# A change to a kernel

A Trainium2 kernel in Tile for eight cores. Each change is traced through the code before it is run; then its result is given, and at the end why.

## The inputs

From the reference program:

~~~python
kernel_name = 'mk_seq_postln_d1_jaxref_r4_dea2df'
~~~

The reference program's inputs, by name, type and shape, before any split over the cores:

~~~text
L0_attn_x: bfloat16 [4, 1024, 256]
L0_attn_norm1_w: bfloat16 [256]
L0_attn_Wx: bfloat16 [256, 256]
L0_attn_Wy: bfloat16 [256, 256]
L0_attn_conv_w: bfloat16 [4, 256]
L0_attn_conv_b: bfloat16 [256]
L0_attn_Wi: bfloat16 [256, 256]
L0_attn_Wa: bfloat16 [256, 256]
L0_attn_lam: bfloat16 [256]
L0_attn_Wo: bfloat16 [256, 256]
L0_attn_norm2_w: bfloat16 [256]
L0_attn_Wg: bfloat16 [256, 1024]
L0_attn_Wu: bfloat16 [256, 1024]
L0_attn_Wd: bfloat16 [1024, 256]
L0_ffn_W1: bfloat16 [256, 1024]
L0_ffn_b1: bfloat16 [1024]
L0_ffn_W2: bfloat16 [1024, 256]
L0_ffn_b2: bfloat16 [256]
~~~

## The kernel

This version passes the check below.

~~~python
import concourse.bass as bass
import concourse.tile as tile
from concourse import mybir
from concourse.libnrt import PhysicalAddress, get_dma_mask_from_physical, logical_to_physical_core_id
from concourse.masks import make_identity
F32 = mybir.dt.float32
BF = mybir.dt.bfloat16
ALU = mybir.AluOpType
ACT = mybir.ActivationFunctionType
AX = mybir.AxisListType
ENG = mybir.EngineType
EPS_RMS = 1e-6
EPS_LN = 1e-5
NWARM = 9
GROUPS = [list(range(8))]
def input_shard_spec():
    return {"L0_attn_x": (("core_a", "core_b"), None, None)}
class K:
    pass
def kernel(tc, ins, outs):
    nc = tc.nc
    with (
        tc.tile_pool(name="cst", bufs=1) as cst,
        tc.tile_pool(name="sb", bufs=2) as sb,
        tc.tile_pool(name="ps", bufs=1, space=bass.MemoryType.PSUM) as ps,
    ):
        recv = [cst.tile([128, 8, 6], F32, name=f"recv{c}") for c in range(2)]
        outg = [cst.tile([128, 8, 256], BF, name=f"outg{t}") for t in range(4)]
        with tc.collective(
            replica_groups=GROUPS,
            shared_outs=[r[:] for r in recv] + [o[:] for o in outg],
            sems=8,
        ) as cc:
            with tc.manual_schedule(engines={ENG.PE, ENG.Activation, ENG.Pool, ENG.SP, ENG.DVE}):
                body(tc, nc, ins, outs, cst, sb, ps, cc, recv, outg)
def body(tc, nc, ins, outs, cst, sb, ps, cc, recv, outg):
    V, S, G, T = nc.vector, nc.scalar, nc.gpsimd, nc.tensor
    out = outs[0]
    x = ins["L0_attn_x"]
    xh = cst.tile([36, 2, 256], BF, name="xh")
    V.memset(xh[:].bitcast(F32), 0.0)
    zero = cst.tile([128, 512], BF, name="zero")
    V.memset(zero[:].bitcast(F32), 0.0)
    xall = cst.tile([128, 8, 256], BF, name="xall")
    xv = x[0].rearrange("(n p) d -> p n d", p=128)
    nc.sync.dma_start(out=xall[:, 0:4, :], in_=xv[:, 0:4, :])
    veca = cst.tile([14, 128], BF, name="veca")
    vecb = cst.tile([10, 128], BF, name="vecb")
    def load_vec(eng, t, r0, nm):
        eng.dma_start(out=t, in_=ins[nm].rearrange("(k p) -> k p", p=128))
    S.preload_act_table(ACT.Sqrt)
    G.dma_start(out=veca[6:14, :], in_=ins["L0_attn_conv_w"].rearrange("t (k p) -> (t k) p", p=128))
    xseg = x[0].rearrange("(s r) d -> s r d", r=256)
    nc.sync.dma_start(out=xh[32:36, :, :], in_=x[0].rearrange("(s r) d -> r s d", r=256)[252:256, 1:3, :])
    nc.sync.dma_start(out=xh[0:4, 1, :], in_=xseg[0, 252:256, :])
    nc.sync.dma_start(out=xall[:, 4:8, :], in_=xv[:, 4:8, :])
    load_vec(nc.sync, veca[0:2, :], 0, "L0_attn_norm1_w")
    load_vec(nc.sync, veca[4:6, :], 0, "L0_attn_lam")
    load_vec(nc.sync, veca[2:4, :], 0, "L0_attn_conv_b")
    W = {}
    def load_w(key, name):
        w = ins[name]
        t = cst.tile([128, w.shape[0] // 128, w.shape[1]], BF, name="w_" + key)
        nc.sync.dma_start(out=t[:], in_=w.rearrange("(k p) n -> p k n", p=128))
        W[key] = t
    load_w("x", "L0_attn_Wx")
    load_w("y", "L0_attn_Wy")
    load_w("a", "L0_attn_Wa")
    load_w("i", "L0_attn_Wi")
    load_w("o", "L0_attn_Wo")
    load_w("g", "L0_attn_Wg")
    load_w("u", "L0_attn_Wu")
    load_vec(nc.sync, vecb[0:2, :], 0, "L0_attn_norm2_w")
    load_vec(nc.sync, vecb[2:10, :], 0, "L0_ffn_b1")
    b2bc = cst.tile([128, 256], BF, name="b2bc")
    nc.sync.dma_start(out=b2bc[:], in_=ins["L0_ffn_b2"].rearrange("(o n) -> o n", o=1).broadcast_to([128, 256]))
    load_w("d", "L0_attn_Wd")
    load_w("1", "L0_ffn_W1")
    load_w("2", "L0_ffn_W2")
    nhalf = cst.tile([128, 2], F32, name="nhalf")
    V.memset(nhalf[:], -0.5)
    epsr = cst.tile([128, 1], F32, name="epsr")
    V.memset(epsr[:], EPS_RMS)
    epsl = cst.tile([128, 1], F32, name="epsl")
    V.memset(epsl[:], EPS_LN)
    ms1 = [cst.tile([128, 3], F32, name=f"ms1{c}") for c in range(2)]
    V.memset(ms1[0][:], 1.0)
    hsel = cst.tile([128, 2], F32, name="hsel")
    V.memset(hsel[:, 0:1], 0.0)
    V.memset(hsel[:, 1:2], 1.0)
    ident = cst.tile([128, 128], BF, name="ident")
    make_identity(nc, ident[:])
    pidV = nc.vector.partition_id()
    pidS = nc.scalar.partition_id()
    half = pidV % 2
    pair = pidV // 2
    halfS = pidS % 2
    hf = cst.tile([128, 1], F32, name="hf")
    V.tensor_copy(out=hf[:], in_=hsel[:, bass.ds(half, 1)])
    def mm_tile(nm, shape=(128, 2, 256)):
        return ps.tile(list(shape), F32, name=nm, tag="mm", bufs=4)
    def tok_tile(nm):
        return ps.tile([128, 2, 256], F32, name=nm, tag="tok", bufs=2)
    def tp_tile(nm, w=256):
        return [ps.tile([128, w], BF, name=nm, tag="tp", bufs=2) for _ in range(2)]
    wtile = [tok_tile("warm")]
    def warm(n, w=512):
        for i in range(n):
            T.matmul(wtile[0][:].rearrange("p a b -> p (a b)")[:, 0:w], lhsT=zero[:, 0:128], rhs=zero[:, 0:w], start=True, stop=True)
    warm(8)
    C = [K(), K()]
    for c in range(2):
        C[c].xt = [xall[:, bass.ds(half * 2 + (4 * c + n), 1), :].rearrange("p a b -> p (a b)") for n in range(2)]
        C[c].xtS = [xall[:, bass.ds(halfS * 2 + (4 * c + n), 1), :].rearrange("p a b -> p (a b)") for n in range(2)]
    def stats(c):
        k = C[c]
        junk = sb.tile([128, 2, 256], BF, name="junk")
        if c == 0:
            V.tensor_tensor_reduce(out=junk[:, 0, :], in0=k.xt[0], in1=k.xt[0], scale=1.0 / 256, scalar=0.0,
                                   op0=ALU.mult, op1=ALU.add, accum_out=ms1[c][:, 0:1])
            junkh = sb.tile([36, 256], BF, name="junkh")
            S.activation(out=junkh[:], in_=xhS, func=ACT.Square, scale=1.0 / 16, accum_out=ms1[c][0:36, 2:3])
            S.activation(out=junk[:, 1, :], in_=k.xtS[1], func=ACT.Square, scale=1.0 / 16, accum_out=ms1[c][:, 1:2])
        else:
            for n in range(2):
                S.activation(out=junk[:, n, :], in_=k.xtS[n], func=ACT.Square, scale=1.0 / 16, accum_out=ms1[c][:, n : n + 1])
    xhS = xh[:, bass.ds(halfS, 1), :].rearrange("p a b -> p (a b)")
    xnh = cst.tile([36, 256], BF, name="xnh")
    def sqrt1_of(c):
        k = C[c]
        w = 3 - c
        k.sd = sb.tile([128, 3], F32, name="sd")
        S.activation(out=k.sd[:, 0:w], in_=ms1[c][:, 0:w], func=ACT.Sqrt, bias=epsr[:])
    def rstd1(c):
        k = C[c]
        w = 3 - c
        if c == 0:
            sqrt1_of(0)
        sd = k.sd
        k.r1 = sb.tile([128, 3], F32, name="rs1")
        V.reciprocal(out=k.r1[:, 0:w], in_=sd[:, 0:w])
        k.xn = sb.tile([128, 2, 256], BF, name="xn")
        if c == 0:
            S.activation(out=xnh[:], in_=xhS, func=ACT.Copy, scale=k.r1[0:36, 2:3])
        for n in range(2):
            V.tensor_scalar(out=k.xn[:, n, :], in0=k.xt[n], scalar1=k.r1[:, n : n + 1], scalar2=None, op0=ALU.mult)
    def tp1(c):
        k = C[c]
        k.tp = tp_tile("tp1", 260)
        b = 32 * c
        for kk in range(2):
            fs = slice(kk * 128, kk * 128 + 128)
            for n in range(2):
                T.transpose(k.tp[kk][:, 4 + n * 128 : 4 + n * 128 + 128], k.xn[:, n, fs], ident[:])
            T.transpose(k.tp[kk][:, 0:4], xnh[b : b + 4, fs], ident[b : b + 4, b : b + 4])
    def vecs_a():
        vf = cst.tile([128, 14], F32, name="vfa")
        vps = ps.tile([128, 14], BF, name="vpsa", tag="tp", bufs=2)
        T.transpose(vps[:], veca[:], ident[0:14, 0:14])
        return vf, vps
    def tT(c):
        k = C[c]
        k.tT = sb.tile([128, 2, 260], BF, name="tT")
        for kk in range(2):
            V.tensor_scalar(out=k.tT[:, kk, :], in0=k.tp[kk][:], scalar1=n1w[:, kk : kk + 1], scalar2=None, op0=ALU.mult)
    def wx(c):
        k = C[c]
        k.xps = []
        for e in range(2):
            p = mm_tile("xps", (128, 260))
            for kk in range(2):
                T.matmul(p[:], lhsT=W["x"][:, kk, e * 128 : e * 128 + 128], rhs=k.tT[:, kk, :], start=kk == 0, stop=kk == 1)
            k.xps.append(p)
    def xb(c):
        k = C[c]
        k.xb = sb.tile([128, 2, 260], BF, name="xb")
        V.tensor_copy(out=k.xb[:, 0, :], in_=k.xps[0][:])
        V.tensor_copy(out=k.xb[:, 1, :], in_=k.xps[1][:])
    def conv(c):
        k = C[c]
        k.cps = []
        for e in range(2):
            p = mm_tile("cps", (128, 256))
            for t in range(4):
                T.matmul(p[:], lhsT=dg[:, e, t, :], rhs=k.xb[:, e, t + 1 : t + 257], start=t == 0, stop=t == 3)
            k.cps.append(p)
    def proj(w, rhs, nm, alloc=None):
        p = (alloc or mm_tile)(nm)
        for e in range(2):
            for kk in range(2):
                T.matmul(p[:, e, :], lhsT=W[w][:, kk, e * 128 : e * 128 + 128], rhs=rhs(kk), start=kk == 0, stop=kk == 1)
        return p
    main = slice(4, 260)
    def y_mm(c):
        k = C[c]
        k.yp = proj("y", lambda kk: k.tT[:, kk, main], "yp", tok_tile if c == 0 else mm_tile)
    def xc_(c, es=(0, 1)):
        k = C[c]
        if 0 in es:
            k.xc = sb.tile([128, 2, 256], BF, name="xc")
        for e in es:
            V.tensor_scalar(out=k.xc[:, e, :], in0=k.cps[e][:], scalar1=cb[:, e : e + 1], scalar2=None, op0=ALU.add)
    def zr_mm(c):
        k = C[c]
        k.zr = []
        for e in range(2):
            p = mm_tile("zr", (128, 256))
            for kk in range(2):
                T.matmul(p[:], lhsT=W["a"][:, kk, e * 128 : e * 128 + 128], rhs=k.xc[:, kk, :], start=kk == 0, stop=kk == 1)
            k.zr.append(p)
    def zi_mm(c):
        k = C[c]
        k.zi = proj("i", lambda kk: k.xc[:, kk, :], "zi")
    def y_evac0():
        k = C[0]
        k.y = sb.tile([128, 2, 256], BF, name="y")
        V.tensor_copy(out=k.y[:], in_=k.yp[:])
        y2 = sb.tile([128, 2, 256], BF, name="y2")
        G.tensor_tensor(out=y2[:], in0=k.y[:], in1=k.y[:], op=ALU.mult)
        G.tensor_scalar(out=y2[:], in0=y2[:], scalar1=0.044715, scalar2=1.0, op0=ALU.mult, op1=ALU.add)
        k.q = sb.tile([128, 2, 256], BF, name="q")
        G.tensor_tensor(out=k.q[:], in0=y2[:], in1=k.y[:], op=ALU.mult)
    def act_tr(c):
        k = C[c]
        k.tr = sb.tile([128, 2, 256], F32, name="tr")
        k.ti = sb.tile([128, 2, 256], BF, name="ti")
        k.a = sb.tile([128, 2, 256], F32, name="a")
        k.sm = sb.tile([128, 2], F32, name="sm")
        for e in range(2):
            if c == 0:
                S.activation(out=k.tr[:, e, :], in_=k.zr[e][:], func=ACT.Tanh, scale=0.5)
            else:
                S.activation(out=k.tr[:, e, :], in_=k.zr[e][:], func=ACT.Tanh, scale=0.5, accum_out=k.sm[:, e : e + 1])
    def act_a(c, e):
        k = C[c]
        S.activation(out=k.a[:, e, :], in_=k.tr[:, e, :], func=ACT.Exp, scale=sp4[:, e : e + 1], bias=sp4[:, e : e + 1])
    def act_ti(c):
        k = C[c]
        S.activation(out=k.ti[:], in_=k.zi[:], func=ACT.Tanh, scale=0.5)
    def parg1():
        k = C[1]
        k.parg = sb.tile([128, 2], F32, name="parg")
        V.scalar_tensor_tensor(out=k.parg[:], in0=k.sm[:], scalar=256.0, in1=sp4[:], op0=ALU.add, op1=ALU.mult)
    def pexp1():
        S.activation(out=C[1].snd[:, 4:6], in_=C[1].parg[:], func=ACT.Exp)
    def m_sq(c, e, eng=None):
        k = C[c]
        if e == 0:
            k.m = sb.tile([128, 2, 256], F32, name="m")
        if eng is not None:
            eng.tensor_tensor(out=k.m[:, e, :], in0=k.a[:, e, :], in1=k.a[:, e, :], op=ALU.mult)
        else:
            V.scalar_tensor_tensor(out=k.m[:, e, :], in0=k.a[:, e, :], scalar=1.0, in1=k.a[:, e, :], op0=ALU.mult, op1=ALU.mult)
    def m_fix(c):
        k = C[c]
        V.tensor_scalar(out=k.m[:], in0=k.m[:], scalar1=1.0, scalar2=-1e-12, op0=ALU.subtract, op1=ALU.min)
    def dve_u(c):
        k = C[c]
        k.u = sb.tile([128, 2, 256], BF, name="u")
        V.scalar_tensor_tensor(out=k.u[:], in0=k.ti[:], scalar=1.0, in1=k.xc[:], op0=ALU.add, op1=ALU.mult)
    def act_sqrt(c):
        k = C[c]
        k.s = sb.tile([128, 2, 256], BF, name="s")
        for e in range(2):
            S.activation(out=k.s[:, e, :], in_=k.m[:, e, :], func=ACT.Sqrt, scale=-0.25)
    def scan_(c):
        k = C[c]
        k.b = sb.tile([128, 2, 256], BF, name="b")
        k.hl = sb.tile([128, 2, 256], F32, name="hl")
        for e in range(2):
            V.tensor_tensor(out=k.b[:, e, :], in0=k.s[:, e, :], in1=k.u[:, e, :], op=ALU.mult)
        for e in range(2):
            V.tensor_tensor_scan(out=k.hl[:, e, :], data0=k.a[:, e, :], data1=k.b[:, e, :], initial=0.0, op0=ALU.mult, op1=ALU.add)
        V.tensor_copy(out=k.snd[:, 0:2], in_=k.hl[:, :, 255])
        inc = cc.remote_dma_broadcast_einops(recv[c][:], k.snd[:], remote_sem=cc.sems[c], repeat="R p f -> S p R f")
        cc.wait_inc(cc.sems[c], inc, acquire=[recv[c][:]])
    def carry(c):
        k = C[c]
        rv = recv[c][:].rearrange("p (b h) f -> p b (h f)", h=2)[:, bass.ds(pair, 1), :].rearrange("p a f -> p (a f)")
        k.cv = sb.tile([128, 2], F32, name="carry")
        V.tensor_scalar(out=k.cv[:], in0=rv[:, 0:2], scalar1=hf[:], scalar2=None, op0=ALU.mult)
    def rescan(c, n, w=128):
        k = C[c]
        if n == 0:
            k.hs = sb.tile([128, 2, 256], BF, name="hs")
            k.hy = sb.tile([128, 2, 256], BF, name="hy")
        lo = n * w
        sl = slice(lo, lo + w)
        for e in range(2):
            init = k.cv[:, e : e + 1] if n == 0 else k.hs[:, e, lo - 1 : lo]
            V.tensor_tensor_scan(out=k.hs[:, e, sl], data0=k.a[:, e, sl], data1=k.b[:, e, sl], initial=init, op0=ALU.mult, op1=ALU.add)
        V.tensor_tensor(out=k.hy[:, :, sl], in0=k.hs[:, :, sl], in1=k.w[:, :, sl], op=ALU.mult)
    def carry1():
        k = C[1]
        rv = recv[1][:].rearrange("p (b h) f -> p b (h f)", h=2)[:, bass.ds(pair, 1), :].rearrange("p a f -> p (a f)")
        LA, PA, HB = rv[:, 0:2], rv[:, 4:6], rv[:, 8:10]
        sel = sb.tile([128, 2, 2], F32, name="sel")
        V.tensor_tensor(out=sel[:, 1, :], in0=PA, in1=HB, op=ALU.mult)
        V.tensor_copy(out=sel[:, 0, :], in_=HB)
        V.tensor_tensor(out=sel[:, 1, :], in0=sel[:, 1, :], in1=LA, op=ALU.add)
        cv = sel[:, bass.ds(half, 1), :].rearrange("p a f -> p (a f)")
        k.cv = cv
    def th0():
        k = C[0]
        k.th = sb.tile([128, 2, 256], BF, name="th")
        S.activation(out=k.th[:], in_=k.q[:], func=ACT.Tanh, scale=0.7978845608028654)
    def w0():
        k = C[0]
        k.w = sb.tile([128, 2, 256], BF, name="wy")
        G.tensor_scalar(out=k.th[:], in0=k.th[:], scalar1=0.5, scalar2=0.5, op0=ALU.mult, op1=ALU.add)
        for n in range(2):
            sl = slice(n * 128, n * 128 + 128)
            G.tensor_tensor(out=k.w[:, :, sl], in0=k.th[:, :, sl], in1=k.y[:, :, sl], op=ALU.mult)
    def y_evac1():
        k = C[1]
        k.y = sb.tile([128, 2, 256], BF, name="y")
        S.activation(out=k.y[:], in_=k.yp[:], func=ACT.Copy)
    def yg1():
        k = C[1]
        k.w = sb.tile([128, 2, 256], BF, name="wy")
        S.activation(out=k.w[:], in_=k.y[:], func=ACT.Gelu_apprx_tanh)
    def hfin0():
        V.tensor_copy(out=C[1].snd[:, 2:4], in_=C[0].hs[:, :, 255])
    def rstd_of(ms, eps, w, nm):
        ve = sb.tile([128, w], F32, name="ve" + nm)
        r = sb.tile([128, w], F32, name="rs" + nm)
        G.tensor_scalar(out=ve[:], in0=ms, scalar1=eps, scalar2=None, op0=ALU.add)
        G.tensor_tensor(out=r[:], in0=ve[:], in1=nhalf[:, 0:w], op=ALU.pow)
        return r
    def mix(c, n, p, last):
        k = C[c]
        sl = slice(n * 128, n * 128 + 128)
        for kk in range(2):
            T.matmul(p, lhsT=k.hy[:, kk, sl], rhs=W["o"][:, kk, :], start=False, stop=last and kk == 1)
    def wo(c, n):
        k = C[c]
        if n == 0:
            k.h1 = {}
            k.ms2 = sb.tile([128, 2], F32, name="ms2")
        tag, nb = ("tok", 2) if c == 0 else ("mm", 4)
        k.h1[n] = ps.tile([128, 256], F32, name="h1", tag=tag, bufs=nb)[:]
        p = k.h1[n]
        T.matmul(p, lhsT=ident[:], rhs=k.xtT[n], start=True, stop=False)
        mix(c, n, p, True)
        junk = sb.tile([128, 256], BF, name="junk2")
        S.activation(out=junk[:], in_=p, func=ACT.Square, scale=1.0 / 16, accum_out=k.ms2[:, n : n + 1])
    def un(c, n):
        k = C[c]
        if n == 0:
            k.un = sb.tile([128, 2, 256], BF, name="un")
            k.tp2 = tp_tile("tp2", 256)
        r = rstd_of(k.ms2[:, n : n + 1], EPS_RMS, 1, "2")
        if n == 0 or c == 0:
            V.tensor_scalar(out=k.un[:, n, :], in0=k.h1[n], scalar1=r[:], scalar2=None, op0=ALU.mult)
        else:
            S.activation(out=k.un[:, n, :], in_=k.h1[n], func=ACT.Copy, scale=r[:])
        for kk in range(2):
            T.transpose(k.tp2[kk][:, n * 128 : n * 128 + 128], k.un[:, n, kk * 128 : kk * 128 + 128], ident[:])
    def uT(c):
        k = C[c]
        k.uT = sb.tile([128, 2, 256], BF, name="uT")
        for kk in range(2):
            if c == 0:
                V.tensor_scalar(out=k.uT[:, kk, :], in0=k.tp2[kk][:], scalar1=n2w[:, kk : kk + 1], scalar2=None, op0=ALU.mult)
            else:
                S.activation(out=k.uT[:, kk, :], in_=k.tp2[kk][:], func=ACT.Copy, scale=n2w[:, kk : kk + 1])
    def gu_mm(c, jj):
        k = C[c]
        if jj == 0:
            k.act = sb.tile([128, 8, 256], BF, name="act")
        k.g = mm_tile("gp")
        k.u = mm_tile("up")
        for wt, p in (("g", k.g), ("u", k.u)):
            for j in range(2):
                J = (jj * 2 + j) * 128
                for kk in range(2):
                    T.matmul(p[:, j, :], lhsT=W[wt][:, kk, J : J + 128], rhs=k.uT[:, kk, :], start=kk == 0, stop=kk == 1)
    def gu_act(c, jj):
        k = C[c]
        gg = sb.tile([128, 2, 256], BF, name="gg", bufs=3)
        S.activation(out=gg[:], in_=k.g[:], func=ACT.Gelu_apprx_tanh)
        V.tensor_tensor(out=k.act[:, jj * 2 : jj * 2 + 2, :], in0=k.u[:], in1=gg[:], op=ALU.mult)
    def gu(c, jj):
        gu_mm(c, jj)
        gu_act(c, jj)
    def ln_stats(src, n, mv):
        st = sb.tile([128, 6], F32, name="st")
        V.bn_stats(out=st[:], in_=src)
        V.bn_aggr(out=mv[:, n, :], in_=st[:])
    def r0(c, n):
        k = C[c]
        if n == 0:
            k.h1s = sb.tile([128, 2, 256], F32, name="h1s")
            k.r0 = sb.tile([128, 2, 256], BF, name="r0")
        S.activation(out=k.h1s[:, n, :], in_=k.h1[n], func=ACT.Copy)
        G.tensor_tensor(out=k.r0[:, n, :], in0=k.h1s[:, n, :], in1=k.xtG[n], op=ALU.add)
    def down(c, n, lo=0, hi=8):
        k = C[c]
        if lo == 0:
            if n == 0:
                k.r1p = {}
            k.r1p[n] = ps.tile([128, 256], F32, name="r1p", tag="tok", bufs=2)
        for j in range(lo, hi):
            T.matmul(k.r1p[n][:], lhsT=k.act[:, j, n * 128 : n * 128 + 128], rhs=W["d"][:, j, :], start=j == 0, stop=False)
        if hi == 8:
            T.matmul(k.r1p[n][:], lhsT=ident[:], rhs=k.r0[:, n, :], start=False, stop=True)
    def ln1(c, n):
        k = C[c]
        if n == 0:
            k.mv1 = sb.tile([128, 2, 2], F32, name="mv")
            k.x1 = sb.tile([128, 2, 256], BF, name="x1")
            k.r3 = {}
        ln_stats(k.r1p[n][:], n, k.mv1)
        k.r3[n] = rstd_of(k.mv1[:, n, 1:2], EPS_LN, 1, "3") if c == 0 else sd_act(k.mv1[:, n, 1:2], "3")
    def sd_act(ms, nm):
        sd = sb.tile([128, 1], F32, name="sd" + nm)
        S.activation(out=sd[:], in_=ms, func=ACT.Sqrt, bias=epsl[:])
        return sd
    def recip(d, n):
        r = sb.tile([128, 1], F32, name="rrec", bufs=4)
        V.reciprocal(out=r[:], in_=d[n][:])
        d[n] = r
    def x1n(c, n):
        k = C[c]
        V.tensor_scalar(out=k.x1[:, n, :], in0=k.r1p[n][:], scalar1=k.mv1[:, n, 0:1], scalar2=k.r3[n][:], op0=ALU.subtract, op1=ALU.mult)
    def x1tp(c, n):
        k = C[c]
        if n == 0:
            k.x1b = sb.tile([128, 2, 256], BF, name="x1b")
        G.tensor_tensor(out=k.x1b[:, n, :], in0=k.x1[:, n, :], in1=b2bc[:], op=ALU.add)
        if n == 0:
            k.tp3 = tp_tile("tp3", 256)
        for kk in range(2):
            T.transpose(k.tp3[kk][:, n * 128 : n * 128 + 128], k.x1[:, n, kk * 128 : kk * 128 + 128], ident[:])
    def x1T(c):
        k = C[c]
        k.x1T = sb.tile([128, 2, 256], BF, name="x1T")
        V.tensor_copy(out=k.x1T[:, 0, :], in_=k.tp3[0][:])
        S.activation(out=k.x1T[:, 1, :], in_=k.tp3[1][:], func=ACT.Copy)
    def w1(c, jj):
        k = C[c]
        if jj == 0:
            k.h = sb.tile([128, 8, 256], BF, name="h")
        p = mm_tile("hp")
        for j in range(2):
            J = (jj * 2 + j) * 128
            for kk in range(2):
                T.matmul(p[:, j, :], lhsT=W["1"][:, kk, J : J + 128], rhs=k.x1T[:, kk, :], start=kk == 0, stop=kk == 1)
        for j in range(2):
            a = jj * 2 + j
            if (c == 0 and jj >= 2) or (c == 1 and jj != 3):
                S.activation(out=k.h[:, a, :], in_=p[:, j, :], func=ACT.Relu, bias=b1[:, a : a + 1])
            else:
                V.tensor_scalar(out=k.h[:, a, :], in0=p[:, j, :], scalar1=b1[:, a : a + 1], scalar2=0.0, op0=ALU.add, op1=ALU.max)
    def w1n(c, jj, n):
        k = C[c]
        if jj == 0 and n == 0:
            k.h = sb.tile([128, 8, 256], BF, name="h")
        sl = slice(n * 128, n * 128 + 128)
        p = mm_tile("hp", (128, 2, 128))
        for j in range(2):
            J = (jj * 2 + j) * 128
            for kk in range(2):
                T.matmul(p[:, j, :], lhsT=W["1"][:, kk, J : J + 128], rhs=k.x1T[:, kk, sl], start=kk == 0, stop=kk == 1)
        for j in range(2):
            a = jj * 2 + j
            if jj < 2 + n:
                S.activation(out=k.h[:, a, sl], in_=p[:, j, :], func=ACT.Relu, bias=b1[:, a : a + 1])
            else:
                V.tensor_scalar(out=k.h[:, a, sl], in0=p[:, j, :], scalar1=b1[:, a : a + 1], scalar2=0.0, op0=ALU.add, op1=ALU.max)
    def w2(c, n, lo=0, hi=8):
        k = C[c]
        if lo == 0:
            if n == 0:
                k.op = {}
                k.mv2 = sb.tile([128, 2, 2], F32, name="mv2")
            tag, nb = ("tok", 2) if c == 0 else ("mm", 4)
            k.op[n] = ps.tile([128, 256], F32, name="op", tag=tag, bufs=nb)
        p = k.op[n]
        for j in range(lo, hi):
            T.matmul(p[:], lhsT=k.h[:, j, n * 128 : n * 128 + 128], rhs=W["2"][:, j, :], start=j == 0, stop=False)
        if hi == 8:
            T.matmul(p[:], lhsT=ident[:], rhs=k.x1b[:, n, :], start=False, stop=True)
    def ln2(c, n):
        k = C[c]
        if n == 0:
            k.r4 = {}
        ln_stats(k.op[n][:], n, k.mv2)
        k.r4[n] = rstd_of(k.mv2[:, n, 1:2], EPS_LN, 1, "4") if c == 0 else sd_act(k.mv2[:, n, 1:2], "4")
    def fin(c, n):
        k = C[c]
        t = 2 * c + n
        o = sb.tile([128, 256], BF, name="o", bufs=4)
        V.tensor_scalar(out=o[:], in0=k.op[n][:], scalar1=k.mv2[:, n, 0:1], scalar2=k.r4[n][:], op0=ALU.subtract, op1=ALU.mult)
        send_to_rank0(t, o)
    def send_to_rank0(t, o):
        gs = [slice(0, 8)] if t < 2 else [slice(0, 4), slice(4, 8)]
        sm = [cc.sems[2 + t]] if t < 2 else [cc.sems[2 * t], cc.sems[2 * t + 1]]
        for arm in tc.SwitchCoreId([ENG.Pool], n=512):
            me = arm.logical % 8
            phys = [
                logical_to_physical_core_id(arm.logical - me + r, arm.node_id_4, trn_type="TRN2") for r in range(8)
            ]
            masks = [get_dma_mask_from_physical(p, phys[0]) for p in phys]
            pa = PhysicalAddress.from_phys(phys[0])
            if me == 0:
                G.tensor_copy(out=outg[t][:, 0, :], in_=o[:])
                for g, cs in zip(gs, sm):
                    cnt = sum(bin(m).count("1") for r, m in enumerate(masks) if r > 0 and g.start <= r < g.stop)
                    cc.wait_inc(cs, cnt, acquire=[outg[t][:, g, :]])
                continue
            cc.remote_dma(
                outg[t][:, me, :],
                o[:],
                remote_sem=sm[me * len(gs) // 8],
                pid=pa.pnc,
                routing_id=pa.rid,
                dma_engine_mask=masks[me],
            )
    def store(c, n):
        t = 2 * c + n
        ov = out.rearrange("b (c h n p) d -> c n p b h d", c=2, h=2, n=2)[c, n]
        og = outg[t][:].rearrange("p (b h) d -> p b h d", h=2)
        for bs in [slice(0, 4)] if c == 0 else [slice(0, 2), slice(2, 4)]:
            for h in range(2):
                nc.sync.dma_start(out=ov[:, bs, h, :], in_=og[:, bs, h, :])
    for c in range(2):
        C[c].snd = cst.tile([128, 6], F32, name=f"snd{c}")
        V.memset(C[c].snd[:], 0.0)
    stats(0)
    vfa, vpsa = vecs_a()
    n1w, cb, lam = vfa[:, 0:2], vfa[:, 2:4], vfa[:, 4:6]
    rstd1(0)
    V.tensor_copy(out=vfa[:], in_=vpsa[:])
    dg = cst.tile([128, 2, 4, 128], BF, name="dg")
    cw = vfa[:, 6:14].rearrange("p (t e) -> p e t", e=2)
    for e in range(2):
        G.tensor_tensor(
            out=dg[:, e, :, :],
            in0=ident[:].unsqueeze(1).broadcast_to([128, 4, 128]),
            in1=cw[:, e, :].unsqueeze(2).broadcast_to([128, 4, 128]),
            op=ALU.mult,
        )
    pidG = nc.gpsimd.partition_id()
    halfG = pidG % 2
    for c in range(2):
        C[c].xtG = [xall[:, bass.ds(halfG * 2 + (4 * c + n), 1), :].rearrange("p a b -> p (a b)") for n in range(2)]
    stats(1)
    sqrt1_of(1)
    tp1(0)
    tT(0)
    warm(1)
    wx(0)
    xb(0)
    y_mm(0)
    spl = cst.tile([128, 2], F32, name="spl")
    S.activation(out=spl[:], in_=lam, func=ACT.Softplus)
    S.preload_act_table(ACT.Exp)
    conv(0)
    xc_(0)
    sp4 = cst.tile([128, 2], F32, name="sp4")
    V.tensor_scalar(out=sp4[:], in0=spl[:], scalar1=-4.0, scalar2=None, op0=ALU.mult)
    rstd1(1)
    zr_mm(0)
    zi_mm(0)
    tp1(1)
    y_evac0()
    act_tr(0)
    act_a(0, 0)
    act_a(0, 1)
    act_ti(0)
    S.preload_act_table(ACT.Sqrt)
    tT(1)
    wx(1)
    vpsb = ps.tile([128, 10], BF, name="vpsb", tag="tp", bufs=2)
    T.transpose(vpsb[:], vecb[:], ident[0:10, 0:10])
    y_mm(1)
    m_sq(0, 0)
    m_sq(0, 1)
    xb(1)
    conv(1)
    m_fix(0)
    vfb = cst.tile([128, 10], F32, name="vfb")
    V.tensor_copy(out=vfb[:], in_=vpsb[:])
    n2w, b1 = vfb[:, 0:2], vfb[:, 2:10]
    dve_u(0)
    act_sqrt(0)
    S.preload_act_table(ACT.Exp)
    scan_(0)
    pidT = nc.tensor.partition_id()
    halfT = pidT % 2
    for c in range(2):
        C[c].xtT = [xall[:, bass.ds(halfT * 2 + (4 * c + n), 1), :].rearrange("p a b -> p (a b)") for n in range(2)]
    xc_(1)
    warm(8)
    th0()
    w0()
    y_evac1()
    zr_mm(1)
    zi_mm(1)
    wtile[0] = mm_tile("warm2")
    act_tr(1)
    act_a(1, 0)
    m_sq(1, 0, G)
    carry(0)
    rescan(0, 0)
    warm(2)
    act_a(1, 1)
    wo(0, 0)
    parg1()
    rescan(0, 1)
    warm(1)
    act_ti(1)
    wo(0, 1)
    pexp1()
    S.preload_act_table(ACT.Sqrt)
    hfin0()
    m_sq(1, 1)
    m_fix(1)
    warm(4)
    un(0, 0)
    dve_u(1)
    act_sqrt(1)
    S.preload_act_table(ACT.Gelu_apprx_tanh)
    warm(1)
    un(0, 1)
    uT(0)
    warm(1)
    scan_(1)
    gu(0, 0)
    yg1()
    gu(0, 1)
    r0(0, 0)
    r0(0, 1)
    carry1()
    rescan(1, 0, 256)
    gu(0, 2)
    gu(0, 3)
    down(0, 0, 0, 3)
    wo(1, 0)
    wo(1, 1)
    down(0, 0, 3, 8)
    un(1, 0)
    down(0, 1, 0, 3)
    un(1, 1)
    ln1(0, 0)
    uT(1)
    down(0, 1, 3, 8)
    x1n(0, 0)
    r0(1, 0)
    r0(1, 1)
    ln1(0, 1)
    gu(1, 0)
    x1n(0, 1)
    gu(1, 1)
    x1tp(0, 0)
    gu(1, 2)
    x1tp(0, 1)
    x1T(0)
    gu(1, 3)
    S.preload_act_table(ACT.Sqrt)
    w1(0, 0)
    w1(0, 1)
    down(1, 0)
    ln1(1, 0)
    down(1, 1)
    recip(C[1].r3, 0)
    ln1(1, 1)
    x1n(1, 0)
    recip(C[1].r3, 1)
    x1n(1, 1)
    w1(0, 2)
    w1(0, 3)
    x1tp(1, 0)
    w2(0, 0)
    x1tp(1, 1)
    x1T(1)
    w2(0, 1)
    ln2(0, 0)
    w1n(1, 0, 0)
    w1n(1, 1, 0)
    ln2(0, 1)
    fin(0, 0)
    w1n(1, 2, 0)
    w1n(1, 3, 0)
    w1n(1, 0, 1)
    w1n(1, 1, 1)
    fin(0, 1)
    w2(1, 0)
    w1n(1, 2, 1)
    ln2(1, 0)
    w1n(1, 3, 1)
    recip(C[1].r4, 0)
    fin(1, 0)
    w2(1, 1)
    ln2(1, 1)
    recip(C[1].r4, 1)
    fin(1, 1)
    pidP = nc.sync.partition_id()
    with tc.If(pidP == 0):
        for c in range(2):
            for n in range(2):
                store(c, n)
~~~

## The check

Each version is built for the chip and then run in the instruction-level simulator with its race detector on. The run must end, and the outputs must be finite and agree with the reference within bounds. A version can fail by a data race, a semaphore race, a deadlock, NaN or inf, wrong values, a read of memory that it has not written, or a refusal by the build. The simulator fills memory that was never written with NaN and refuses most reads of bytes that still belong to an earlier tile. Tile gives a tile its slot at its first write; tiles of one tag take their slots in the order in which the code first writes them, while other ready work may be reordered; a deadlock over slots is found when the kernel is built.

## Change 1, to the kernel above

~~~diff
--- before.py
+++ after.py
@@ -199,6 +199,9 @@
         if 0 in es:
             k.xc = sb.tile([128, 2, 256], BF, name="xc")
         for e in es:
+            if c == 1 and e == 0:
+                S.activation(out=k.xc[:, e, :], in_=k.cps[e][:], func=ACT.Identity, bias=cb[:, e : e + 1])
+                continue
             V.tensor_scalar(out=k.xc[:, e, :], in0=k.cps[e][:], scalar1=cb[:, e : e + 1], scalar2=None, op0=ALU.add)
     def zr_mm(c):
         k = C[c]
@@ -254,6 +257,13 @@
     def m_fix(c):
         k = C[c]
         V.tensor_scalar(out=k.m[:], in0=k.m[:], scalar1=1.0, scalar2=-1e-12, op0=ALU.subtract, op1=ALU.min)
+    def pool_u1(step):
+        k = C[1]
+        if step == 0:
+            k.u = sb.tile([128, 2, 256], BF, name="u")
+            G.tensor_scalar(out=k.ti[:], in0=k.ti[:], scalar1=1.0, scalar2=None, op0=ALU.add)
+        else:
+            G.tensor_tensor(out=k.u[:], in0=k.ti[:], in1=k.xc[:], op=ALU.mult)
     def dve_u(c):
         k = C[c]
         k.u = sb.tile([128, 2, 256], BF, name="u")
@@ -263,12 +273,16 @@
         k.s = sb.tile([128, 2, 256], BF, name="s")
         for e in range(2):
             S.activation(out=k.s[:, e, :], in_=k.m[:, e, :], func=ACT.Sqrt, scale=-0.25)
+    def scan_b(c):
+        k = C[c]
+        k.b = sb.tile([128, 2, 256], BF, name="b")
+        for e in range(2):
+            V.tensor_tensor(out=k.b[:, e, :], in0=k.s[:, e, :], in1=k.u[:, e, :], op=ALU.mult)
     def scan_(c):
         k = C[c]
-        k.b = sb.tile([128, 2, 256], BF, name="b")
+        if c == 0:
+            scan_b(0)
         k.hl = sb.tile([128, 2, 256], F32, name="hl")
-        for e in range(2):
-            V.tensor_tensor(out=k.b[:, e, :], in0=k.s[:, e, :], in1=k.u[:, e, :], op=ALU.mult)
         for e in range(2):
             V.tensor_tensor_scan(out=k.hl[:, e, :], data0=k.a[:, e, :], data1=k.b[:, e, :], initial=0.0, op0=ALU.mult, op1=ALU.add)
         V.tensor_copy(out=k.snd[:, 0:2], in_=k.hl[:, :, 255])
@@ -342,44 +356,82 @@
         p = k.h1[n]
         T.matmul(p, lhsT=ident[:], rhs=k.xtT[n], start=True, stop=False)
         mix(c, n, p, True)
+    def sq_act(c, n):
+        k = C[c]
         junk = sb.tile([128, 256], BF, name="junk2")
-        S.activation(out=junk[:], in_=p, func=ACT.Square, scale=1.0 / 16, accum_out=k.ms2[:, n : n + 1])
-    def un(c, n):
-        k = C[c]
+        S.activation(out=junk[:], in_=k.h1[n], func=ACT.Square, scale=1.0 / 16, accum_out=k.ms2[:, n : n + 1])
+    def sq_dve(c, n):
+        k = C[c]
+        junk = sb.tile([128, 256], BF, name="junk3")
+        V.tensor_tensor_reduce(out=junk[:], in0=k.h1[n], in1=k.h1[n], scale=1.0 / 256, scalar=EPS_RMS,
+                               op0=ALU.mult, op1=ALU.add, accum_out=k.ms2[:, n : n + 1])
+    def eps_add(c, n):
+        V.tensor_scalar(out=C[c].ms2[:, n : n + 1], in0=C[c].ms2[:, n : n + 1], scalar1=EPS_RMS, scalar2=None, op0=ALU.add)
+    def rms_pow(c, n):
+        k = C[c]
+        if n == 0:
+            k.rr = sb.tile([128, 2], F32, name="rr")
+        G.tensor_tensor(out=k.rr[:, n : n + 1], in0=k.ms2[:, n : n + 1], in1=nhalf[:, 0:1], op=ALU.pow)
+    def un0(n):
+        k = C[0]
         if n == 0:
             k.un = sb.tile([128, 2, 256], BF, name="un")
             k.tp2 = tp_tile("tp2", 256)
-        r = rstd_of(k.ms2[:, n : n + 1], EPS_RMS, 1, "2")
-        if n == 0 or c == 0:
-            V.tensor_scalar(out=k.un[:, n, :], in0=k.h1[n], scalar1=r[:], scalar2=None, op0=ALU.mult)
-        else:
-            S.activation(out=k.un[:, n, :], in_=k.h1[n], func=ACT.Copy, scale=r[:])
+        V.tensor_scalar(out=k.un[:, n, :], in0=k.h1[n], scalar1=k.rr[:, n : n + 1], scalar2=None, op0=ALU.mult)
         for kk in range(2):
             T.transpose(k.tp2[kk][:, n * 128 : n * 128 + 128], k.un[:, n, kk * 128 : kk * 128 + 128], ident[:])
-    def uT(c):
-        k = C[c]
-        k.uT = sb.tile([128, 2, 256], BF, name="uT")
+    def h1b1(n):
+        k = C[1]
+        if n == 0:
+            k.h1b = sb.tile([128, 2, 256], BF, name="h1b")
+        S.activation(out=k.h1b[:, n, :], in_=k.h1[n], func=ACT.Copy)
+    def diag1(n):
+        k = C[1]
+        if n == 0:
+            k.dr = sb.tile([128, 2, 128], BF, name="dr")
+        V.tensor_scalar(out=k.dr[:, n, :], in0=ident[:], scalar1=k.rr[:, n : n + 1], scalar2=None, op0=ALU.mult)
+    def utp1(n):
+        k = C[1]
+        if n == 0:
+            k.tp2 = [ps.tile([128, 256], F32, name="tp2", tag="tp", bufs=2) for _ in range(2)]
         for kk in range(2):
-            if c == 0:
-                V.tensor_scalar(out=k.uT[:, kk, :], in0=k.tp2[kk][:], scalar1=n2w[:, kk : kk + 1], scalar2=None, op0=ALU.mult)
-            else:
-                S.activation(out=k.uT[:, kk, :], in_=k.tp2[kk][:], func=ACT.Copy, scale=n2w[:, kk : kk + 1])
+            T.matmul(k.tp2[kk][:, n * 128 : n * 128 + 128], lhsT=k.h1b[:, n, kk * 128 : kk * 128 + 128], rhs=k.dr[:, n, :], start=True, stop=True)
+    def uT(c, kk):
+        k = C[c]
+        if kk == 0:
+            k.uT = sb.tile([128, 2, 256], BF, name="uT")
+            V.tensor_scalar(out=k.uT[:, kk, :], in0=k.tp2[kk][:], scalar1=n2w[:, kk : kk + 1], scalar2=None, op0=ALU.mult)
+        else:
+            S.activation(out=k.uT[:, kk, :], in_=k.tp2[kk][:], func=ACT.Copy, scale=n2w[:, kk : kk + 1])
     def gu_mm(c, jj):
         k = C[c]
         if jj == 0:
             k.act = sb.tile([128, 8, 256], BF, name="act")
-        k.g = mm_tile("gp")
-        k.u = mm_tile("up")
+        if c == 0 and jj == 2:
+            k.gs = [mm_tile("gp"), mm_tile("gp")]
+            k.us = [mm_tile("up"), mm_tile("up")]
+        if c == 0 and jj >= 2:
+            k.g, k.u = k.gs[jj - 2], k.us[jj - 2]
+        else:
+            k.g, k.u = mm_tile("gp"), mm_tile("up")
         for wt, p in (("g", k.g), ("u", k.u)):
             for j in range(2):
                 J = (jj * 2 + j) * 128
                 for kk in range(2):
                     T.matmul(p[:, j, :], lhsT=W[wt][:, kk, J : J + 128], rhs=k.uT[:, kk, :], start=kk == 0, stop=kk == 1)
-    def gu_act(c, jj):
-        k = C[c]
+    def gu_gelu(c, jj):
+        k = C[c]
+        k.gg = getattr(k, "gg", {})
         gg = sb.tile([128, 2, 256], BF, name="gg", bufs=3)
         S.activation(out=gg[:], in_=k.g[:], func=ACT.Gelu_apprx_tanh)
-        V.tensor_tensor(out=k.act[:, jj * 2 : jj * 2 + 2, :], in0=k.u[:], in1=gg[:], op=ALU.mult)
+        k.gg[jj] = (gg, k.u)
+    def gu_mul(c, jj):
+        k = C[c]
+        gg, u = k.gg[jj]
+        V.tensor_tensor(out=k.act[:, jj * 2 : jj * 2 + 2, :], in0=u[:], in1=gg[:], op=ALU.mult)
+    def gu_act(c, jj):
+        gu_gelu(c, jj)
+        gu_mul(c, jj)
     def gu(c, jj):
         gu_mm(c, jj)
         gu_act(c, jj)
@@ -390,10 +442,12 @@
     def r0(c, n):
         k = C[c]
         if n == 0:
-            k.h1s = sb.tile([128, 2, 256], F32, name="h1s")
             k.r0 = sb.tile([128, 2, 256], BF, name="r0")
-        S.activation(out=k.h1s[:, n, :], in_=k.h1[n], func=ACT.Copy)
-        G.tensor_tensor(out=k.r0[:, n, :], in0=k.h1s[:, n, :], in1=k.xtG[n], op=ALU.add)
+            if c == 0:
+                k.h1b = sb.tile([128, 2, 256], F32, name="h1s")
+        if c == 0:
+            S.activation(out=k.h1b[:, n, :], in_=k.h1[n], func=ACT.Copy)
+        G.tensor_tensor(out=k.r0[:, n, :], in0=k.h1b[:, n, :], in1=k.xtG[n], op=ALU.add)
     def down(c, n, lo=0, hi=8):
         k = C[c]
         if lo == 0:
@@ -521,7 +575,7 @@
         t = 2 * c + n
         ov = out.rearrange("b (c h n p) d -> c n p b h d", c=2, h=2, n=2)[c, n]
         og = outg[t][:].rearrange("p (b h) d -> p b h d", h=2)
-        for bs in [slice(0, 4)] if c == 0 else [slice(0, 2), slice(2, 4)]:
+        for bs in [slice(0, 4)] if t < 2 else [slice(0, 2), slice(2, 4)]:
             for h in range(2):
                 nc.sync.dma_start(out=ov[:, bs, h, :], in_=og[:, bs, h, :])
     for c in range(2):
@@ -586,13 +640,14 @@
     dve_u(0)
     act_sqrt(0)
     S.preload_act_table(ACT.Exp)
+    xc_(1, (0,))
     scan_(0)
     pidT = nc.tensor.partition_id()
     halfT = pidT % 2
     for c in range(2):
         C[c].xtT = [xall[:, bass.ds(halfT * 2 + (4 * c + n), 1), :].rearrange("p a b -> p (a b)") for n in range(2)]
-    xc_(1)
-    warm(8)
+    xc_(1, (1,))
+    warm(7)
     th0()
     w0()
     y_evac1()
@@ -611,41 +666,67 @@
     rescan(0, 1)
     warm(1)
     act_ti(1)
+    pool_u1(0)
+    pexp1()
+    sq_act(0, 0)
+    S.preload_act_table(ACT.Sqrt)
     wo(0, 1)
-    pexp1()
-    S.preload_act_table(ACT.Sqrt)
     hfin0()
     m_sq(1, 1)
+    eps_add(0, 0)
+    rms_pow(0, 0)
+    sq_dve(0, 1)
+    rms_pow(0, 1)
+    pool_u1(1)
     m_fix(1)
     warm(4)
-    un(0, 0)
-    dve_u(1)
+    un0(0)
     act_sqrt(1)
+    warm(1)
+    un0(1)
+    scan_b(1)
+    uT(0, 0)
+    uT(0, 1)
     S.preload_act_table(ACT.Gelu_apprx_tanh)
-    warm(1)
-    un(0, 1)
-    uT(0)
     warm(1)
     scan_(1)
     gu(0, 0)
+    gu(0, 1)
     yg1()
-    gu(0, 1)
     r0(0, 0)
     r0(0, 1)
     carry1()
-    rescan(1, 0, 256)
-    gu(0, 2)
-    gu(0, 3)
+    rescan(1, 0)
+    gu_mm(0, 2)
+    gu_gelu(0, 2)
+    rescan(1, 1)
+    gu_mm(0, 3)
+    gu_gelu(0, 3)
+    wo(1, 0)
     down(0, 0, 0, 3)
-    wo(1, 0)
+    sq_act(1, 0)
+    h1b1(0)
     wo(1, 1)
-    down(0, 0, 3, 8)
-    un(1, 0)
-    down(0, 1, 0, 3)
-    un(1, 1)
+    sq_act(1, 1)
+    h1b1(1)
+    gu_mul(0, 2)
+    eps_add(1, 0)
+    rms_pow(1, 0)
+    gu_mul(0, 3)
+    eps_add(1, 1)
+    rms_pow(1, 1)
+    down(0, 0, 3, 4)
+    down(0, 1, 0, 4)
+    down(0, 0, 4, 8)
+    down(0, 1, 4, 7)
+    diag1(0)
+    diag1(1)
+    utp1(0)
+    utp1(1)
+    down(0, 1, 7, 8)
+    uT(1, 0)
+    uT(1, 1)
     ln1(0, 0)
-    uT(1)
-    down(0, 1, 3, 8)
     x1n(0, 0)
     r0(1, 0)
     r0(1, 1)
@@ -665,14 +746,14 @@
     ln1(1, 0)
     down(1, 1)
     recip(C[1].r3, 0)
+    w1(0, 2)
     ln1(1, 1)
     x1n(1, 0)
     recip(C[1].r3, 1)
     x1n(1, 1)
-    w1(0, 2)
     w1(0, 3)
+    w2(0, 0)
     x1tp(1, 0)
-    w2(0, 0)
     x1tp(1, 1)
     x1T(1)
     w2(0, 1)
~~~

### Trace

1. The hunks, in order.
- `xc_`: for c=1, e=0 the evacuation of a `cps` bank (tag mm) moves to ScalarE with `ACT.Identity`.
- `pool_u1`: C[1].u is built on GpSimd in two steps, in place in `ti`.
- `scan_b`: the products into `b` leave `scan_` for chunk 1.
- `wo`, `sq_act`, `sq_dve`, `eps_add`, `rms_pow`: new RMS statistics in `ms2` and `rr`, with scratch `junk2` and `junk3`.
- `un0`, `h1b1`, `diag1`, `utp1`, `uT`: chunk 1 is normalised and transposed by a matmul with a diagonal; `tp2` becomes F32 for it.
- `gu_mm`, `gu_gelu`, `gu_mul`: `gs` and `us` tiles in tag mm, and a dictionary `gg`.
- `r0`: the C[1] operand becomes the BF `h1b`.
- `store`: `c == 0` becomes `t < 2`.
- Main order: `warm(7)`, and moved calls through `w2(0, 0)`.

2. `xc_(1, (0,))` allocates `k.xc` and writes e=0 from ScalarE. `xc_(1, (1,))` has no 0 in `es`, so it does not reallocate, and VectorE writes e=1. The bias `cb` is `vfa[:, 2:4]`, filled by `V.tensor_copy(out=vfa[:], in_=vpsa[:])` much earlier. ScalarE may read PSUM and write SBUF. `zr_mm(1)` comes after both halves.

3. `pool_u1(0)` follows `act_ti(1)`, and all its operands are in SBUF. `pool_u1(1)` reads both halves of `xc`. Both `scan_b(1)` and `scan_(1)` follow, so `k.u` and `k.b` exist. `gu_mm(1, 0)` rebinds C[1].u only later. The value (ti+1)·xc matches `dve_u`.

4. Could the engines wait in a ring here? VectorE runs `eps_add(0, 0)`, `sq_dve(0, 1)`, `m_fix(1)`, `un0(0)`, `un0(1)`, `scan_b(1)`, `uT(0, 0)`. ScalarE runs `sq_act(0, 0)`, `act_sqrt(1)`, `uT(0, 1)`. GpSimd runs `pool_u1(0)`, `rms_pow(0, 0)`, `rms_pow(0, 1)`, `pool_u1(1)`. `un0` needs `rr`, which needs `ms2`, which needs `wo`; `act_sqrt(1)` needs `m_fix(1)`; `scan_b(1)` needs both `act_sqrt(1)` and `pool_u1(1)`. Every arrow points to an earlier call, so no ring forms.

5. Tag mm has four slots. After `gu(0, 0)` and `gu(0, 1)` fill them, first writes run gs[0], us[0], gs[1], us[1], although the `tile()` calls run gp, gp, up, up. The two pairs wait for the slots that `gu_gelu(0, 0)`, `gu_mul(0, 0)` and the same calls of trip 1 free. `wo(1, 0)` can take gs[0]'s slot after `gu_gelu(0, 2)`. Is `wo(1, 1)` stuck? gs[1] is freed by `gu_gelu(0, 3)`, earlier on ScalarE. If us[0]'s slot were taken instead, `gu_mul(0, 2)` follows `rescan(1, 1)` on VectorE, and neither reads `wo(1, 1)`. It closes both ways.

6. Tag tok: `h1(0,0)` and `h1(0,1)` are last read by the `r0(0, n)` copies, before `gu_gelu(0, 2)` on ScalarE. `down(0, 0, 0, 3)` reads act 0, 1, 2 and takes the first slot; `down(0, 1, 0, 4)` takes the other. Chunk 0 n=0 covers j = 0–2, 3, 4–7; n=1 covers 0–3, 4–6, 7. Each has one `start` at j=0 and the `r0` matmul at `hi == 8`. The two open groups are in separate tiles and banks, so neither clears the other's bits.

7. `utp1` has lhsT `h1b` [tok, feat], rhs `dr` [tok, tok], and output [feat, tok] = h1·rr: a scaled transpose. An F32 [128, 256] tile is 1024 bytes, within a bank. The second n starts again in the same bank at columns 128:256; the Trainium skill's page "PSUM — Partial Sum Buffer" says that `first_mm` clears bits and not data, so columns 0:128 survive. `tp2` for chunk 1 waits for `uT(0, 0)` and `uT(0, 1)`, both earlier. `h1b1(0)` and `h1b1(1)` write `h1b` before `utp1` and `r0(1, n)` read it.

8. Chunk 1 statistics: `sq_act(1, n)`, `eps_add(1, n)`, `rms_pow(1, n)`, `diag1(n)` chain through one `ms2` and one `rr`. GpSimd touches only SBUF in `rms_pow`. `rescan(1, 1)` starts from `hs[:, e, 127:128]`, written by `rescan(1, 0)`, and `yg1` fills `w` first.

9. `sq_dve(0, 1)` is `V.tensor_tensor_reduce(out=junk[:], in0=k.h1[n], in1=k.h1[n], ...)`. Where is `k.h1[1]` of C[0]? `wo` sets `k.h1[n] = ps.tile([128, 256], F32, name="h1", tag=tag, bufs=nb)[:]`, so it is PSUM. Both tensor inputs are therefore PSUM. The earlier call of this instruction in `stats(0)` reads `k.xt[0]`, a slice of the SBUF tile `xall`, and does not cover this case.

10. Is that operand pair legal? The Trainium skill's page "PSUM — Partial Sum Buffer" states that a VectorE instruction may take at most one tensor input from PSUM, and that with two the second is read as zeros without an error. The listed exceptions are pointer scalars and the match pairs; `in0` and `in1` are neither, and the rule does not exempt equal addresses. Every other new VectorE read is clean: `gu_mul` pairs PSUM `u` with SBUF `gg`; `un0` and `uT` take one PSUM tensor and a pointer scalar.

11. The consequence if it ran so: the products are 0 and `ms2[:, 1]` = EPS_RMS = 1e-6, so `rms_pow(0, 1)` gives 1e-6^(-0.5) = 1000. `un0(1)` then multiplies those 128 tokens by 1000 in place of their rstd, and `gu` is wrong for them. Nothing overwrites that column: `eps_add(0, 0)` touches column 0 only. If the operand rule is enforced, the instruction is refused first.

12. The tail: `w1(0, 2)` before `ln1(1, 1)` needs only `x1T(0)` and an mm slot. `w2(0, 0)` takes a tok slot freed by `x1n(1, 0)`, and `w1(0, 3)` has already been issued, so `h` is complete. `store` with `t < 2` selects the same tiles as `c == 0`, since t = 2c + n.

13. Weighing: slots, orders, names and accumulation groups close. One fault is left, certain on every schedule: `sq_dve(0, 1)` has two PSUM tensor inputs, which VectorE does not allow. Enforced at the build, it is a refusal, met before any value; unenforced but modelled as on the chip, it is a factor of 1000 in one tile. The printed lines do not show which, and a simulator that ignores the limit would let the version through. The forecast is a refusal over the operand, with real doubt.

Verdict before the run: the build refuses it (chance of passing: 42 in 100).

### Result

The version was refused by the build.

~~~text
AssertionError: custom_op TENSOR_TENSOR_REDUCE: in0 and in1 are both PSUM; copy one to SBUF first
~~~

## Trying a fix

Steps 9 and 10 found it. The message's TENSOR_TENSOR_REDUCE is the call in `sq_dve`; its `in0` and `in1` are both `k.h1[n]`, the PSUM tile from `wo`. The repair keeps the square on VectorE with an SBUF operand; no other printed call pairs two PSUM inputs.

~~~diff
--- before.py
+++ after.py
@@ -364,5 +364,7 @@
         k = C[c]
         junk = sb.tile([128, 256], BF, name="junk3")
-        V.tensor_tensor_reduce(out=junk[:], in0=k.h1[n], in1=k.h1[n], scale=1.0 / 256, scalar=EPS_RMS,
+        h1c = sb.tile([128, 256], F32, name="h1c")
+        V.tensor_copy(out=h1c[:], in_=k.h1[n])
+        V.tensor_tensor_reduce(out=junk[:], in0=h1c[:], in1=h1c[:], scale=1.0 / 256, scalar=EPS_RMS,
                                op0=ALU.mult, op1=ALU.add, accum_out=k.ms2[:, n : n + 1])
     def eps_add(c, n):
~~~

The copy reads one PSUM tensor, and the reduce then reads only SBUF, as the call in `stats(0)` does. The F32 copy loses nothing. It costs two slots of 1 KiB per partition, and it sits on VectorE directly before its reader, so no ring arises. A pass is likely; the doubt lies in a second fault, since the build stopped before it had judged the PSUM slots, the moved calls or any value. Chance of passing: 86 in 100.

The patched version passed the check.

The run confirms that, with `h1c` in SBUF, the build accepts `sq_dve` and the whole patched version agrees with the reference; it was not run on a chip. The patch cures the fault: both inputs now come from SBUF. It keeps the square on VectorE and gives up only the direct PSUM read, at the price of one more VectorE instruction and a tile. The run did not test the change's other hunks one by one.

## Why change 1 failed

The rule that decides the case is the build's own: a `tensor_tensor_reduce` may not take both tensor inputs from PSUM, and naming one tile twice is no exception. The Trainium skill's page "PSUM — Partial Sum Buffer" gives the same limit for VectorE. Before the change, `wo` squared the tile with `S.activation`, which has a single tensor input, so the limit did not arise.

On a chip. The build refuses this version, so no program exists and nothing reaches a chip.

The trace in hindsight. The forecast of a refusal over the operand was right. Steps 9 and 10 decided it. The result settles the doubt left open in step 13, whether the build enforces the limit: it does. The pass of the patched version shows that no second fault that the check finds lay behind this one. The zero product and the factor of 1000 in step 11 were offered as the unenforced case and were not run.

To carry over. When a sum of squares moves from ScalarE to `tensor_tensor_reduce` on VectorE, check where the squared tile lives: at most one of `in0` and `in1` may be in PSUM, and one PSUM tile passed as both counts as two PSUM inputs, just as two different tiles do.
